# A change to a kernel

A Trainium2 kernel in Tile for eight cores. Each change is traced through the code before it is run; then its result is given, and at the end why.

## The inputs

From the reference program:

~~~python
kernel_name = 'mk_flamingo_gated_d1_seqx_r4_b3d528'
~~~

The reference program's inputs, by name, type and shape, before any split over the cores:

~~~text
x: bfloat16 [4, 512, 256]
ctx_1024: bfloat16 [4, 512, 256]
g_xattn: bfloat16 [1]
g_ffn: bfloat16 [1]
L0_xattn_W_kv: bfloat16 [256, 512]
L0_xattn_W_q: bfloat16 [256, 256]
L0_xattn_W_proj: bfloat16 [256, 256]
L0_xattn_b_proj: bfloat16 [256]
L0_ffn_gate_w: bfloat16 [8, 256]
L0_ffn_w_up: bfloat16 [8, 768, 256]
L0_ffn_w_down: bfloat16 [8, 256, 384]
L0_ffn_sg_gate: bfloat16 [384, 256]
L0_ffn_sg_up: bfloat16 [384, 256]
L0_ffn_sg_down: bfloat16 [256, 384]
~~~

## The kernel

This version passes the check below.

~~~python
import concourse.bass as bass
from concourse import bass_isa, mybir
from concourse.masks import make_identity
BF = mybir.dt.bfloat16
F32 = mybir.dt.float32
ALU = mybir.AluOpType
ACT = mybir.ActivationFunctionType
EPS = 1e-5
SUM_LO = 1e-25
SUM_HI = 1e30
CORES = ("core_a", "core_b", "hbm")
def input_shard_spec():
    return {
        "x": (("core_a", "core_b"), "hbm", None),
        "ctx_1024": (("core_a", "core_b"), None, None),
        "L0_ffn_w_up": (CORES, None, None),
        "L0_ffn_w_down": (CORES, None, None),
    }
def kernel(tc, ins, outs):
    with (
        tc.sbuf_pool(name="const", bufs=1) as cp,
        tc.sbuf_pool(name="work", bufs=2) as wp,
        tc.psum_pool(name="ps_s", bufs=2) as ps_s,
        tc.psum_pool(name="ps_acc", bufs=2) as ps_acc,
        tc.psum_pool(name="ps_w", bufs=2) as ps_w,
        tc.manual_schedule(engines={mybir.EngineType.PE, mybir.EngineType.Activation, mybir.EngineType.DVE, mybir.EngineType.Pool}),
    ):
        body(tc, ins, outs, cp, wp, ps_s, ps_acc, ps_w)
def body(tc, ins, outs, cp, wp, ps_s, ps_acc, ps_w):
    nc = tc.nc
    V, G, A, T, S = nc.vector, nc.gpsimd, nc.scalar, nc.tensor, nc.sync
    out = outs[0]
    n = 128
    def load(eng, shape, src, name):
        t = cp.tile(shape, BF, name=name)
        eng.dma_start(out=t[:], in_=src)
        return t
    x_src = ins["x"][0].rearrange("(t p) d -> p t d", p=128)
    ctx_src = ins["ctx_1024"][0].rearrange("(t p) d -> p t d", p=128)
    kv_src = ins["L0_xattn_W_kv"][:].rearrange("(t p) d -> p t d", p=128)
    x_sb = cp.tile([128, 2, 256], BF, name="x_sb")
    ctx_sb = cp.tile([128, 4, 256], BF, name="ctx_sb")
    wkv = cp.tile([128, 2, 512], BF, name="wkv")
    S.dma_start(out=x_sb[:, 0], in_=x_src[:, 0])
    A.dma_start(out=ctx_sb[:, 0:2], in_=ctx_src[:, 0:2])
    S.dma_start(out=wkv[:, :, 0:256], in_=kv_src[:, :, 0:256])
    A.dma_start(out=ctx_sb[:, 2:4], in_=ctx_src[:, 2:4])
    wq = load(S, [128, 2, 256], ins["L0_xattn_W_q"][:].rearrange("(t p) d -> p t d", p=128), "wq")
    S.dma_start(out=wkv[:, :, 256:512], in_=kv_src[:, :, 256:512])
    S.dma_start(out=x_sb[:, 1], in_=x_src[:, 1])
    up_e = load(S, [128, 6, 256], ins["L0_ffn_w_up"][0].rearrange("(t p) d -> p t d", p=128), "up_e")
    dn_e = load(S, [128, 2, 384], ins["L0_ffn_w_down"][0].rearrange("(t p) f -> p t f", p=128), "dn_e")
    gate_s = load(S, [128, 3, 256], ins["L0_ffn_sg_gate"][:].rearrange("(t p) d -> p t d", p=128), "gate_s")
    up_s = load(S, [128, 3, 256], ins["L0_ffn_sg_up"][:].rearrange("(t p) d -> p t d", p=128), "up_s")
    dn_s = load(S, [128, 2, 384], ins["L0_ffn_sg_down"][:].rearrange("(t p) f -> p t f", p=128), "dn_s")
    wp_sb = load(S, [128, 2, 256], ins["L0_xattn_W_proj"][:].rearrange("(t p) d -> p t d", p=128), "wp_sb")
    bp = load(S, [128, 256], ins["L0_xattn_b_proj"][:].partition_broadcast(128), "bp")
    xb = cp.tile([128, 2, 256], F32, name="xb")
    gw = cp.tile([128, 256], BF, name="gw")
    G.memset(gw[:], 0.0)
    S.dma_start(out=gw[0:8], in_=ins["L0_ffn_gate_w"][:])
    gg = cp.tile([128, 2], BF, name="gg")
    S.dma_start(out=gg[:, 0:1], in_=ins["g_xattn"][:].partition_broadcast(128))
    S.dma_start(out=gg[:, 1:2], in_=ins["g_ffn"][:].partition_broadcast(128))
    ident = cp.tile([128, 128], BF, name="ident")
    make_identity(nc, ident[:])
    nhalf = cp.tile([128, 2], F32, name="nhalf")
    G.memset(nhalf[:], -0.5)
    warm = cp.tile([128, 2], F32, name="warm")
    A.activation(out=warm[:], in_=nhalf[:], func=ACT.Exp)
    mask = cp.tile([128, 8], F32, name="mask")
    G.memset(mask[:], 1.0)
    G.affine_select(out=mask[:], in_=mask[:], compare_op=ALU.is_ge, fill=0.0, base=0, pattern=[[-16, 8]], channel_multiplier=1)
    G.affine_select(out=mask[:], in_=mask[:], compare_op=ALU.is_ge, fill=0.0, base=15, pattern=[[16, 8]], channel_multiplier=-1)
    maskb = cp.tile([128, 8], BF, name="maskb")
    G.tensor_copy(maskb[:], mask[:])
    zer = cp.tile([128, 512], BF, name="zer")
    V.memset(zer[:], 0.0)
    Vp = cp.tile([128, 4, 16, 32], BF, name="Vp")
    sf = cp.tile([128, 4, 512], F32, name="sf")
    pr = cp.tile([128, 4, 512], BF, name="pr")
    mx2 = cp.tile([128, 2, 512], F32, name="mx2")
    oT = cp.tile([128, 128], BF, name="oT")
    onesb = cp.tile([128, 128], BF, name="onesb")
    G.memset(onesb[:], 1.0)
    Va = cp.tile([128, 4, 16, 17], BF, name="Va")
    G.memset(Va[:, :, :, 16:17], 1.0)
    th = cp.tile([128, 2], F32, name="th")
    hth = cp.tile([128, 1], F32, name="hth")
    def rstd_of(mv, k):
        rs = wp.tile([128, 2], F32, name="rs")
        V.tensor_scalar(rs[:, 0:k], mv[:, 0:k, 1], EPS, None, ALU.add)
        G.tensor_tensor(rs[:, 0:k], rs[:, 0:k], nhalf[:, 0:k], ALU.pow)
        return rs
    xn = cp.tile([128, 2, 256], BF, name="xn")
    ln = {}
    def ln1a(t):
        st = wp.tile([128, 1, 6], F32, name="st")
        mv = wp.tile([128, 1, 2], F32, name="mv")
        V.bn_stats(st[:, 0], x_sb[:, t])
        V.bn_aggr(mv[:, 0], st[:, 0])
        ln[t] = mv, rstd_of(mv, 1)
    def ln1b(t):
        mv, rs1 = ln[t]
        V.tensor_scalar(xn[:, t], x_sb[:, t], mv[:, 0, 0:1], rs1[:, 0:1], ALU.subtract, ALU.mult)
    ctxT = cp.tile([128, 2, 512], BF, name="ctxT")
    def ctrans(kh):
        pt = ps_s.tile([128, 2, 2, 128], BF, name="pt", tag="s")
        for k in range(2):
            for c in range(2):
                T.transpose(pt[:, c, k], ctx_sb[:, 2 * kh + k, c * 128 : (c + 1) * 128], ident[:])
        A.copy(ctxT[:, :, kh * 256 : (kh + 1) * 256], pt[:].rearrange("p c k q -> p c (k q)"))
    xnT = cp.tile([128, 2, 256], BF, name="xnT")
    KT = cp.tile([128, 2, 512], BF, name="KT")
    QT = cp.tile([128, 2, 256], BF, name="QT")
    QTm = cp.tile([128, 2, 8, 256], BF, name="QTm")
    def kproj(g, lo, hi, eng):
        pk = ps_w.tile([128, 512], F32, name="pk", tag="w")
        for c in range(2):
            T.matmul(pk[:, lo:hi], lhsT=wkv[:, c, g * 128 : (g + 1) * 128], rhs=ctxT[:, c, lo:hi], start=c == 0, stop=c == 1)
        (A.copy if eng is A else V.tensor_copy)(KT[:, g, lo:hi], pk[:, lo:hi])
    def xtrans(t):
        pt = ps_w.tile([128, 2, 128], BF, name="pt", tag="w")
        for c in range(2):
            T.transpose(pt[:, c], xn[:, t, c * 128 : (c + 1) * 128], ident[:])
        V.tensor_copy(xnT[:, :, t * n : (t + 1) * n], pt[:])
    def qproj(g):
        pq = ps_acc.tile([128, n], F32, name="pq", tag="acc")
        for c in range(2):
            T.matmul(pq[:], lhsT=wq[:, c, g * 128 : (g + 1) * 128], rhs=xnT[:, c, 0:n], start=c == 0, stop=c == 1)
        return pq
    def qproj1():
        pq = ps_w.tile([128, 2, n], F32, name="pq1", tag="w")
        for g in range(2):
            for c in range(2):
                T.matmul(pq[:, g], lhsT=wq[:, c, g * 128 : (g + 1) * 128], rhs=xnT[:, c, n:], start=c == 0, stop=c == 1)
        V.tensor_copy(QT[:, :, n:], pq[:])
    def qmask(g, t, hq, eng, src=None):
        sl = slice(t * n, (t + 1) * n)
        src = QT[:, g, sl] if src is None else src[:]
        hs = slice(4 * hq, 4 * hq + 4)
        eng.tensor_tensor(QTm[:, g, hs, sl], src.unsqueeze(1).to_broadcast([128, 4, n]), maskb[:, hs].unsqueeze(2).to_broadcast([128, 4, n]), ALU.mult)
    def vproj(kk):
        pv = ps_w.tile([128, 2, 256], F32, name="pv", tag="w")
        for j in range(2):
            k = 2 * kk + j
            for c in range(2):
                T.matmul(pv[:, j], lhsT=ctxT[:, c, k * 128 : (k + 1) * 128], rhs=wkv[:, c, 256:512], start=c == 0, stop=c == 1)
        V.tensor_copy(Va[:, 2 * kk : 2 * kk + 2, :, 0:16], pv[:].rearrange("p j (h d) -> p j h d", d=16))
    pes = {}
    Os = [None, None]
    def sunit(ti, u, go=True):
        q, kh = divmod(u, 2)
        g, hq = divmod(q, 2)
        s = ps_s.tile([128, 2, 4, n], F32, name="s", tag="s")
        for j in range(2):
            k = 2 * kh + j
            T.matmul(s[:, j], lhsT=KT[:, g, k * 128 : (k + 1) * 128], rhs=QTm[:, g, 4 * hq : 4 * hq + 4, ti * n : (ti + 1) * n], start=True, stop=True)
        pes[ti, u] = s
        if go:
            eunit(ti, u)
    def eunit(ti, u):
        s = pes[ti, u]
        pe = wp.tile([128, 2, 4, n], BF, name="pe", bufs=8)
        A.activation(out=pe[:], in_=s[:], func=ACT.Exp, scale=0.25)
        pes[ti, u] = pe
    def pvunit(ti, q):
        if q == 0:
            Os[ti] = ps_acc.tile([128, 16, 17], F32, name="O", tag="acc")
        for hh in range(4):
            h = 4 * q + hh
            for k in range(4):
                T.matmul(Os[ti][:, h], lhsT=pes[ti, 2 * q + k // 2][:, k % 2, hh], rhs=Va[:, k, h], start=k == 0, stop=k == 3)
    mine = [cp.tile([128, 768], BF, name=f"mine{k}") for k in range(3)]
    wall = [cp.tile([128, 8, 768], BF, name=f"wall{k}") for k in range(3)]
    wsh = cp.tile([128, 3, 768], BF, name="wsh")
    ofin = [cp.tile([128, 256], BF, name=f"ofin{k}") for k in range(2)]
    oall = [cp.tile([128, 8, 256], BF, name=f"oall{k}") for k in range(2)]
    PIECES = [(0, 0, 128)] + [(1, lo, lo + 32) for lo in (0, 32, 64, 96)]
    gT = cp.tile([128, 2, 8], BF, name="gT")
    def wpiece(dst, gate, up, dn, ft, evac=True):
        pw = ps_w.tile([128, 6, 128], BF, name="pw", tag="w")
        for gu, src in ((0, gate), (1, up)):
            for c in range(2):
                T.transpose(pw[:, 2 * gu + c], src[:, ft, c * 128 : (c + 1) * 128], ident[:])
        for c in range(2):
            T.transpose(pw[:, 4 + c], dn[:, c, ft * 128 : (ft + 1) * 128], ident[:])
        if evac:
            V.tensor_copy(dst, pw[:].rearrange("p a b -> p (a b)"))
        return pw
    with tc.collective(
        replica_groups=[list(range(8))],
        shared_outs=[w[:] for w in wall] + [oall[k][lo:hi] for k, lo, hi in PIECES],
        sems=8,
    ) as cc:
        def own(ft):
            wpiece(mine[ft][:], up_e[:, 0:3], up_e[:, 3:6], dn_e, ft)
            inc = cc.remote_dma_broadcast_einops(wall[ft][:], mine[ft][:], remote_sem=cc.sems[ft], repeat="R p f -> S p R f")
            cc.wait_inc(cc.sems[ft], inc, acquire=[wall[ft][:]])
        def shared(ft, evac=True):
            return wpiece(wsh[:, ft], gate_s, up_s, dn_s, ft, evac)
        def shared_evac(ft, pw):
            V.tensor_copy(wsh[:, ft], pw[:].rearrange("p a b -> p (a b)"))
        def gates():
            pg = ps_w.tile([128, 2, 128], BF, name="pg", tag="w")
            for c in range(2):
                T.transpose(pg[:, c], gw[:, c * 128 : (c + 1) * 128], ident[:])
            V.tensor_copy(gT[:], pg[:, :, 0:8])
        x1s = [cp.tile([128, 256], F32, name=f"x1_{k}") for k in range(2)]
        xTs = [cp.tile([128, 2, n], BF, name=f"xT_{k}") for k in range(2)]
        accs = [cp.tile([128, 256], F32, name=f"acc_{k}") for k in range(2)]
        combs = [cp.tile([128, 8], F32, name=f"comb_{k}") for k in range(2)]
        tmp = {}
        def check(ti):
            sums = Os[ti][:, :, 16]
            cl = wp.tile([128, 16], F32, name="cl")
            V.tensor_scalar(cl[:], sums, SUM_LO, SUM_HI, ALU.max, ALU.min)
            bad = wp.tile([128, 16], BF, name="bad")
            V.tensor_tensor(bad[:], cl[:], sums, ALU.not_equal)
            tmp["bad", ti] = bad
        def flag(ti):
            pn = ps_w.tile([128, 16], F32, name="pn", tag="w")
            T.matmul(pn[:], lhsT=onesb[:], rhs=tmp["bad", ti][:], start=True, stop=True)
            fl = wp.tile([1, 1], mybir.dt.int32, name="fl")
            V.tensor_reduce(fl[:], pn[0:1, :], axis=mybir.AxisListType.X, op=ALU.max)
            tmp["fl", ti] = fl
        def guard(ti):
            reg = nc.values_load(tmp["fl", ti][0:1, 0:1], engines=[mybir.EngineType.PE, mybir.EngineType.Activation, mybir.EngineType.DVE, mybir.EngineType.Pool])
            with tc.If(reg != 0):
                exact(ti, tmp[ti])
        def exact(ti, On):
            ps = ps_w.tile([128, 512], F32, name="ps", tag="w")
            V.memset(Vp[:], 0.0)
            V.tensor_copy(Vp[:, :, :, 0:17], Va[:])
            for q in range(4):
                g, hq = divmod(q, 2)
                for k in range(4):
                    T.matmul(ps[:], lhsT=KT[:, g, k * 128 : (k + 1) * 128], rhs=QTm[:, g, 4 * hq : 4 * hq + 4, ti * n : (ti + 1) * n], start=True, stop=True)
                    V.tensor_copy(sf[:, k], ps[:])
                V.tensor_tensor(mx2[:], sf[:, 0:2], sf[:, 2:4], ALU.max)
                V.tensor_tensor(mx2[:, 0], mx2[:, 0], mx2[:, 1], ALU.max)
                G.partition_all_reduce(mx2[:, 1], mx2[:, 0], 128, bass_isa.ReduceOp.max)
                V.tensor_tensor(sf[:], sf[:], mx2[:, 1].unsqueeze(1).to_broadcast([128, 4, 512]), ALU.subtract)
                A.activation(out=sf[:], in_=sf[:], func=ACT.Tanh, scale=0.125)
                V.tensor_scalar(sf[:], sf[:], -1.0, 1.0, ALU.mult, ALU.add)
                V.reciprocal(sf[:], sf[:])
                V.tensor_scalar(pr[:], sf[:], 2.0, -1.0, ALU.mult, ALU.add)
                for k in range(4):
                    T.matmul(ps[:], lhsT=Vp[:, k, 4 * q : 4 * q + 4], rhs=pr[:, k], start=k == 0, stop=k == 3)
                for h in range(4):
                    V.tensor_copy(oT[32 * h : 32 * h + 32], ps[32 * h : 32 * h + 32, h * n : (h + 1) * n])
                pt = ps[:, 0:128].rearrange("p (h d) -> p h d", d=32)
                T.matmul(ps[:, 0:128], lhsT=oT[:], rhs=ident[:], start=True, stop=True)
                rx = wp.tile([128, 4, 1], F32, name="rx")
                V.reciprocal(rx[:], pt[:, :, 16:17])
                V.tensor_tensor(On[:, q * 64 : (q + 1) * 64].rearrange("p (h d) -> p h d", d=16), pt[:, :, 0:16], rx[:].to_broadcast([n, 4, 16]), ALU.mult)
        def mid1r(ti):
            rec = wp.tile([128, 16, 1], F32, name="rec")
            V.reciprocal(rec[:], Os[ti][:, :, 16:17])
            tmp[ti] = rec
        def mid1(ti):
            O = Os[ti]
            rec = tmp[ti]
            On = wp.tile([128, 256], BF, name="On")
            V.tensor_tensor(On[:].rearrange("p (h d) -> p h d", d=16), O[:, :, 0:16], rec[:].to_broadcast([n, 16, 16]), ALU.mult)
            tmp[ti] = On
        def copyT(ti, dst, src):
            (V.tensor_copy if ti == 0 else A.copy)(dst, src)
        def mid1b(ti):
            pt = ps_w.tile([128, 2, 128], BF, name="pt2", tag="w")
            for c in range(2):
                T.transpose(pt[:, c], tmp[ti][:, c * 128 : (c + 1) * 128], ident[:])
            OnT = wp.tile([128, 2, n], BF, name="OnT")
            copyT(ti, OnT[:], pt[:])
            tmp[ti] = OnT
        def mid2(ti):
            pp = ps_w.tile([128, 256], F32, name="pp", tag="w")
            for c in range(2):
                T.matmul(pp[:], lhsT=tmp[ti][:, c], rhs=wp_sb[:, c], start=c == 0, stop=c == 1)
            x1 = x1s[ti]
            V.scalar_tensor_tensor(x1[:], pp[:], th[:, 0:1], xb[:, ti], ALU.mult, ALU.add)
        def mid2s(ti):
            x1 = x1s[ti]
            st2 = wp.tile([128, 1, 6], F32, name="st2")
            mv2 = wp.tile([128, 1, 2], F32, name="mv2")
            V.bn_stats(st2[:, 0], x1[:])
            V.bn_aggr(mv2[:, 0], st2[:, 0])
            rs2 = rstd_of(mv2, 1)
            tmp[ti] = mv2, rs2
        def mid2b(ti):
            mv2, rs2 = tmp[ti]
            x1 = x1s[ti]
            xn2 = wp.tile([128, 256], BF, name="xn2")
            V.tensor_scalar(xn2[:], x1[:], mv2[:, 0, 0:1], rs2[:, 0:1], ALU.subtract, ALU.mult)
            tmp[ti] = xn2
        def mid3(ti):
            pt = ps_w.tile([128, 2, 128], BF, name="pt3", tag="w")
            for c in range(2):
                T.transpose(pt[:, c], tmp[ti][:, c * 128 : (c + 1) * 128], ident[:])
            V.tensor_copy(xTs[ti][:], pt[:])
        def mid4(ti):
            pl = ps_w.tile([128, 8], F32, name="pl", tag="w")
            for c in range(2):
                T.matmul(pl[:], lhsT=xTs[ti][:, c], rhs=gT[:, c], start=c == 0, stop=c == 1)
            m8 = wp.tile([128, 8], F32, name="m8")
            V.max(m8[:], pl[:])
            nb = wp.tile([128, 1], F32, name="nb")
            V.tensor_scalar(nb[:], m8[:, 0:1], m8[:, 1:2], -0.5, ALU.add, ALU.mult)
            sel = wp.tile([128, 8], F32, name="sel")
            V.tensor_scalar(sel[:], pl[:], m8[:, 1:2], hth[:], ALU.is_ge, ALU.mult)
            sg = wp.tile([128, 8], F32, name="sg")
            A.activation(out=sg[:], in_=pl[:], func=ACT.Tanh, bias=nb[:])
            tmp[ti] = sg, sel
        def mid4b(ti):
            sg, sel = tmp[ti]
            V.scalar_tensor_tensor(combs[ti][:], sg[:], 1.0, sel[:], ALU.add, ALU.mult)
        order = [(8, f) for f in range(3)] + [(e, f) for e in range(8) for f in range(3)]
        order[3:11] = [(0, 0), (0, 1), (1, 0), (1, 1), (0, 2), (1, 2), (2, 0), (2, 1)]
        Ys = {}
        pend = []
        def W(e, f):
            return wsh[:, f] if e == 8 else wall[f][:, e]
        def gu_mm(ti, us, big):
            ug = g_mm(ti, us, big)
            u_mm(ti, ug)
            return ug
        def g_mm(ti, us, big=True):
            m = 4 if big else 2
            gu = (ps_s if big else ps_w).tile([128, 2, m, n], F32, name="gu", tag="s" if big else "w")
            for ui, (e, f) in enumerate(us):
                w = W(e, f)
                for k in range(2):
                    T.matmul(gu[:, 0, ui], lhsT=w[:, k * 128 : (k + 1) * 128], rhs=xTs[ti][:, k], start=k == 0, stop=k == 1)
            return us, gu
        def u_mm(ti, ug):
            us, gu = ug
            for ui, (e, f) in enumerate(us):
                w = W(e, f)
                for k in range(2):
                    r = xTs[ti][:, k]
                    T.matmul(gu[:, 1, ui], lhsT=w[:, 256 + k * 128 : 256 + (k + 1) * 128], rhs=r, start=k == 0, stop=k == 1)
        def silu(ug):
            us, gu = ug
            nu = len(us)
            h1 = wp.tile([128, 4, n], F32, name="h1", bufs=3)
            A.activation(out=h1[:, :nu], in_=gu[:, 0, :nu], func=ACT.Silu)
            return us, gu, h1
        def mul(ug):
            us, gu, h1 = ug
            nu = len(us)
            hh = wp.tile([128, 4, n], BF, name="hh", bufs=4)
            V.tensor_tensor(hh[:, :nu], h1[:, :nu], gu[:, 1, :nu], ALU.mult)
            return us, hh
        def silu_t(ug):
            us, gu = ug
            nu = len(us)
            tt = wp.tile([128, 4, n], F32, name="tt")
            A.activation(out=tt[:, :nu], in_=gu[:, 0, :nu], func=ACT.Tanh, scale=0.5)
            return us, gu, tt
        def mul_t(ug):
            us, gu, tt = ug
            nu = len(us)
            hh = wp.tile([128, 4, n], BF, name="hh", bufs=4)
            h1 = wp.tile([128, 4, n], F32, name="h1", bufs=3)
            V.scalar_tensor_tensor(h1[:, :nu], tt[:, :nu], 1.0, gu[:, 0, :nu], ALU.add, ALU.mult)
            V.scalar_tensor_tensor(hh[:, :nu], h1[:, :nu], 0.5, gu[:, 1, :nu], ALU.mult, ALU.mult)
            return us, hh
        def y_unit(ti, uh):
            us, hh = uh
            for ui, (e, f) in enumerate(us):
                if f == 0:
                    odd = e in (1, 3, 5)
                    Ys[ti, e] = (ps_w if odd else ps_acc).tile([128, 256], F32, name="Y", tag="w" if odd else "acc")
                T.matmul(Ys[ti, e][:], lhsT=hh[:, ui], rhs=W(e, f)[:, 512:768], start=f == 0, stop=f == 2)
                if f == 2:
                    pend.append((ti, e))
        def flush():
            while pend:
                ti, e = pend.pop(0)
                base, w = (x1s[ti], th[:, 1:2]) if e == 8 else (accs[ti], combs[ti][:, e : e + 1])
                dst = ofin[ti] if e == 7 else accs[ti]
                V.scalar_tensor_tensor(dst[:], Ys[ti, e][:], w, base[:], ALU.mult, ALU.add)
        def fin(ti):
            dst = out.rearrange("b (h t) d -> t (b h) d", h=2)
            for j, (k, lo, hi) in enumerate(PIECES):
                if k == ti:
                    inc = cc.remote_dma_broadcast_einops(oall[k][lo:hi], ofin[k][lo:hi], remote_sem=cc.sems[3 + j], repeat="R p f -> S p R f")
                    cc.wait_inc(cc.sems[3 + j], inc, acquire=[oall[k][lo:hi]])
                    S.dma_start(out=dst[k * n + lo : k * n + hi], in_=oall[k][lo:hi])
        def spin(k):
            dm = ps_acc.tile([128, 512], F32, name="dm", tag="acc")
            for _ in range(k):
                T.matmul(dm[:], lhsT=zer[:, 0:128], rhs=zer[:], start=True, stop=True)
        spin(6)
        ln1a(0)
        ln1b(0)
        ctrans(0)
        ctrans(1)
        xtrans(0)
        kproj(0, 0, 256, A)
        pq = qproj(0)
        kproj(0, 256, 512, A)
        qmask(0, 0, 0, V, pq)
        pq1 = qproj(1)
        V.tensor_copy(QT[:, 1, 0:n], pq1[:])
        sunit(0, 0)
        qmask(0, 0, 1, V, pq)
        sunit(0, 1)
        ln1a(1)
        kproj(1, 0, 512, V)
        ln1b(1)
        qmask(1, 0, 0, G)
        qmask(1, 0, 1, G)
        sunit(0, 2)
        vproj(0)
        sunit(0, 3)
        vproj(1)
        xtrans(1)
        sunit(0, 4)
        sunit(0, 5)
        own(0)
        pvunit(0, 0)
        qproj1()
        sunit(0, 6)
        for g in range(2):
            for hq in range(2):
                qmask(g, 1, hq, V if g + hq == 0 else G)
        pvunit(0, 1)
        own(1)
        sunit(0, 7)
        A.activation(out=th[:], in_=gg[:], func=ACT.Tanh)
        G.tensor_scalar(hth[:], th[:, 1:2], 0.5, None, ALU.mult)
        for t in range(2):
            G.tensor_scalar(xb[:, t], bp[:], th[:, 0:1], None, ALU.mult)
            G.tensor_tensor(xb[:, t], xb[:, t], x_sb[:, t], ALU.add)
        gates()
        own(2)
        sunit(1, 0)
        pvunit(0, 2)
        sunit(1, 1)
        pvunit(0, 3)
        check(0)
        mid1r(0)
        sunit(1, 2)
        flag(0)
        mid1(0)
        p0 = shared(0, False)
        guard(0)
        mid1b(0)
        shared_evac(0, p0)
        sunit(1, 3)
        mid2(0)
        mid2s(0)
        pvunit(1, 0)
        sunit(1, 4)
        shared(1)
        sunit(1, 5)
        pvunit(1, 1)
        sunit(1, 6)
        mid2b(0)
        mid3(0)
        p2 = shared(2, False)
        mid4(0)
        shared_evac(2, p2)
        sunit(1, 7)
        pvunit(1, 2)
        mid4b(0)
        u0 = silu_t(gu_mm(0, order[0:3], True))
        groups = [order[i : i + 4] for i in range(3, 27, 4)]
        pvunit(1, 3)
        g0 = silu(gu_mm(0, groups[0], True))
        u0 = mul_t(u0)
        check(1)
        mid1r(1)
        mid1(1)
        g1 = silu(gu_mm(0, groups[1], True))
        y_unit(0, u0)
        h0 = mul(g0)
        flag(1)
        flush()
        y_unit(0, h0)
        g2 = silu(gu_mm(0, groups[2], True))
        guard(1)
        mid1b(1)
        h1 = mul(g1)
        y_unit(0, h1)
        g3 = silu(gu_mm(0, groups[3], True))
        h2 = mul(g2)
        flush()
        mid2(1)
        h3 = mul(g3)
        y_unit(0, h2)
        mid2s(1)
        g4 = silu(gu_mm(0, groups[4], True))
        flush()
        mid2b(1)
        h4 = mul(g4)
        y_unit(0, h3)
        g5 = silu(gu_mm(0, groups[5], True))
        mid3(1)
        flush()
        h5 = mul(g5)
        y_unit(0, h4)
        a = silu(gu_mm(1, order[0:3], True))
        flush()
        prev = mul(a)
        y_unit(0, h5)
        for i, us in enumerate(groups[:5]):
            g = silu(gu_mm(1, us, True))
            flush()
            if i == 0:
                fin(0)
            if i == 1:
                mid4(1)
            cur = mul(g)
            if i == 1:
                mid4b(1)
            y_unit(1, prev)
            prev = cur
        e0 = silu(gu_mm(1, order[23:26], True))
        flush()
        e0 = mul(e0)
        e1 = mul(silu(gu_mm(1, order[26:27], False)))
        y_unit(1, prev)
        flush()
        y_unit(1, e0)
        flush()
        y_unit(1, e1)
        flush()
        fin(1)
~~~

## The check

Each version is built for the chip and then run in the instruction-level simulator with its race detector on. The run must end, and the outputs must be finite and agree with the reference within bounds. A version can fail by a data race, a semaphore race, a deadlock, NaN or inf, wrong values, a read of memory that it has not written, or a refusal by the build. The simulator fills memory that was never written with NaN and refuses most reads of bytes that still belong to an earlier tile. Tile gives a tile its slot at its first write; tiles of one tag take their slots in the order in which the code first writes them, while other ready work may be reordered; a deadlock over slots is found when the kernel is built. The race detector takes semaphore waits and drains, with what follows from them, as order. Queue order serves between TensorE's matmuls and transposes, except in the row-tile case below; on another engine it does not order a compute instruction's write after an earlier compute instruction's read, whatever the distance. It also counts as data races, when nothing orders them, two engines on one PSUM bank and 32-partition quadrant, reads included; two matmuls from different row tiles of one tiling mode into one bank and quadrant; and two Pool instructions in which different Q7 cores both read or both write the same 16 partitions, the cores being counted from each operand's start partition. A wait on an engine's compute instruction covers its earlier compute instructions. Most reads of SBUF or PSUM bytes last written under another tensor's name are refused, padding included.

## Change 1, to the kernel above

~~~diff
--- before.py
+++ after.py
@@ -321,9 +321,8 @@
         def W(e, f):
             return wsh[:, f] if e == 8 else wall[f][:, e]
         def gu_mm(ti, us, big):
-            ug = g_mm(ti, us, big)
-            u_mm(ti, ug)
-            return ug
+            us, gu = g_mm(ti, us, big)
+            return us, gu, u_mm(ti, (us, gu))
         def g_mm(ti, us, big=True):
             m = 4 if big else 2
             gu = (ps_s if big else ps_w).tile([128, 2, m, n], F32, name="gu", tag="s" if big else "w")
@@ -334,16 +333,22 @@
             return us, gu
         def u_mm(ti, ug):
             us, gu = ug
+            ums = []
             for ui, (e, f) in enumerate(us):
                 w = W(e, f)
                 for k in range(2):
                     r = xTs[ti][:, k]
-                    T.matmul(gu[:, 1, ui], lhsT=w[:, 256 + k * 128 : 256 + (k + 1) * 128], rhs=r, start=k == 0, stop=k == 1)
+                    um = T.matmul(gu[:, 1, ui], lhsT=w[:, 256 + k * 128 : 256 + (k + 1) * 128], rhs=r, start=k == 0, stop=k == 1)
+                    ums.append(um)
+            return ums
+        def free_of(act, ums):
+            for um in ums:
+                tc.declare_no_dep(from_inst=act.ins, to_inst=um.ins, reason="the activation reads the gate half, the matmul writes the up half")
         def silu(ug):
-            us, gu = ug
+            us, gu, ums = ug
             nu = len(us)
             h1 = wp.tile([128, 4, n], F32, name="h1", bufs=3)
-            A.activation(out=h1[:, :nu], in_=gu[:, 0, :nu], func=ACT.Silu)
+            free_of(A.activation(out=h1[:, :nu], in_=gu[:, 0, :nu], func=ACT.Silu), ums)
             return us, gu, h1
         def mul(ug):
             us, gu, h1 = ug
@@ -352,10 +357,10 @@
             V.tensor_tensor(hh[:, :nu], h1[:, :nu], gu[:, 1, :nu], ALU.mult)
             return us, hh
         def silu_t(ug):
-            us, gu = ug
+            us, gu, ums = ug
             nu = len(us)
             tt = wp.tile([128, 4, n], F32, name="tt")
-            A.activation(out=tt[:, :nu], in_=gu[:, 0, :nu], func=ACT.Tanh, scale=0.5)
+            free_of(A.activation(out=tt[:, :nu], in_=gu[:, 0, :nu], func=ACT.Tanh, scale=0.5), ums)
             return us, gu, tt
         def mul_t(ug):
             us, gu, tt = ug
~~~

### Trace

1. The diff, hunk by hunk.
 - `gu_mm` now returns `us, gu, u_mm(ti, (us, gu))`, three values instead of two.
 - `u_mm` collects each up-half matmul handle in `ums`. Its writes stay on `gu[:, 1, ui]`, tag "s" or "w".
 - New `free_of(act, ums)` calls `tc.declare_no_dep(from_inst=act.ins, to_inst=um.ins, ...)` for each handle.
 - `silu` unpacks three values and frees its Silu activation (reads `gu[:, 0, :nu]`, writes `h1`).
 - `silu_t` does the same for the Tanh activation (writes `tt`).
 - No pool, shape, semaphore or index changes.

2. Does the plumbing hold? `g_mm` still returns `us, gu`, so `us, gu = g_mm(ti, us, big)` unpacks two. Every call of `silu` and `silu_t` takes its argument straight from `gu_mm`: `u0`, `g0` to `g5`, `a`, the loop's `g`, `e0` and `e1`. `mul` and `mul_t` receive `(us, gu, h1)` or `(us, gu, tt)`, as before. `len(ums)` is 2·nu: 6 for `order[0:3]`, 8 for a group, 2 for `order[26:27]`. Arity closes. No operand changes, so engine legality is unaffected.

3. What edge is given up? In program order, PE issues the gate matmuls into `gu[:, 0]`, then the up matmuls into `gu[:, 1]`, and the activation is traced after both. `from_inst` is the activation and `to_inst` the earlier matmul, so the declaration reads as: the activation need not wait for the up matmuls. The gate matmuls are not in `ums`, so the true read-after-write on `gu[:, 0]` stays. A wait on the last gate matmul covers PE instructions up to it, and the up matmuls come after it. Hence once the edge is gone, activation and up matmuls may overlap.

4. Is overlap harmless for the big form, first trip `gu_mm(0, order[0:3], True)`? The tile is `[128, 2, 4, 128]` F32. One half is 4·128·4 = 2048 bytes, exactly one bank per partition; the tile covers 4096 bytes, two banks. Slots are padded to banks, so `gu[:, 0]` is bank b and `gu[:, 1]` is bank b+1. With nu = 3 the Tanh reads bytes 0 to 1535 of bank b, and the up matmuls write bytes 2048 to 3583, in bank b+1. The Trainium skill's PSUM page puts the collision hazard at bank and 32-partition quadrant, and measured different banks as clean. The suspicion closes here.

5. Middle trips: groups of four units, nu = 4. Silu reads bytes 0 to 2047 of bank b; up matmuls fill 2048 to 4095 in bank b+1. `e0` with `order[23:26]` is nu = 3, also big. All of these remain disjoint by bank.

6. Last trip: `e1 = mul(silu(gu_mm(1, order[26:27], False)))`. Here `m = 2` and the pool is `ps_w`. The tile is `[128, 2, 2, 128]` F32: one half is 2·128·4 = 1024 bytes, the whole tile 2048 bytes, a single bank. `gu[:, 0, 0]` occupies bytes 0 to 511 and `gu[:, 1, 0]` bytes 1024 to 1535 of that same bank. Both use 128 partitions, so all four quadrants are shared. The stated reason, gate half against up half, speaks of bytes; it does not separate banks here.

7. Does anything else order the Silu of `e1` against its two up matmuls? PE issues gate k=0, gate k=1, up k=0, up k=1.
 - The Silu's remaining PE need is gate k=1, which precedes the up matmuls and so covers neither.
 - Its other need is the `h1` slot. With `bufs=3`, and `h1` tiles in order `groups[2]`, `groups[3]`, `groups[4]`, `e0`, `e1`, the slot comes from `groups[3]`; that waits on an earlier `mul` on DVE, which waited on an earlier unit's up matmuls.
 - The preceding ACT work is `e0`'s Silu, itself released from `e0`'s up matmuls; in any case these lie before `e1`'s gates on PE.
 - In the other direction, the up matmuls need `xTs[1]`, `wall[2]` and the "w" slot, none produced by this Silu.
 No path orders the pair either way.

8. Does the later consumer rescue it? `mul` reads `gu[:, 1, :nu]` and `h1`, so DVE waits for both the up matmuls and the Silu. That orders both before the multiply, not against each other. The byte values could still be right, but the check counts a ScalarE read and a TensorE write on one bank and quadrant as a race, and the PSUM page says the chip reports such a pair as a collision whichever columns are touched.

9. Remaining places. `mul_t` reads `gu[:, 0]` and `gu[:, 1]` on DVE after both producers, with its edges kept. Slot reuse of "s" and "w" tiles still waits on all accessors, since only activation-to-up pairs were named. The up half's `start=True` clears written-bits of its bank, not data; in `e1` the gate group is already complete, so its sum survives. No value fault or cyclic wait arises.

10. Weighing: the two-bank tiles are safe, but the single-bank tile of `e1` loses the edge that kept ScalarE off a bank TensorE is writing. What might spare it is a builder that keeps the same-bank dependency despite the declaration, which the printed lines do not show. The forecast is a data race, as a PSUM bank conflict, between the Silu of `order[26:27]` and its up matmuls.

Verdict before the run: it fails with a data race (chance of passing: 10 in 100).

### Result

The version failed with a data race.

~~~text
concourse.bass_interp.WorkerRaceCondition: Worker process crashed during simulation: 1 (exit code 1), 2 (exit code 1), 3 (exit code 1), 4 (exit code 1), 5 (exit code 1), 6 (exit code 1), 7 (exit code 1), 8 (exit code 1)
Worker 1 raised bass_rust.PsumBankConflict: PSUM bank conflict (core 0): Activation READ(gu_1262) and the earlier PE WRITE(gu_1262) both use PSUM bank 7, partitions 0-31, and nothing orders them: the earlier instruction is PE instruction #1036 and engine Activation is only synchronized with PE instructions through #1032. Two engines may not access one 2048-byte PSUM bank within the same 32-partition quadrant at the same time, reads included and whether or not their bytes overlap (here partitions 0-127 on PE and 0-127 on Activation): the bank is one single-ported RAM per partition and the hardw [cut]
Prior Instruction I-1266 :  PE Matmult out=[dt.float32@gu_1262_set+256:[[512, 128], [1, 128]]] in=[dt.bfloat16@xT_1_195_set+128:[[256, 128], [1, 128]], dt.bfloat16@wall2_182_set+5760:[[6144, 128], [1, 128]]] start_tensor_calc=False stop_tensor_calc=True tile_size=(128, 128) tile_position=(0, 0) ldweights=False  update:S[PE_88]+=2 layer=timed_kernel
Current Instruction I-1268 : ACT Activation wait:S[PE_88]>=588 out=[dt.float32@h1_1267_set:[[512, 128], [1, 128]]] in=[dt.float32@gu_1262_set:[[512, 128], [1, 128]], 0, 1, 0] func=ActivationFunctionType.Silu  update:S[Activation_88]++1 layer=timed_kernel
Prior Instruction Traceback:
File "kernel.py", line 28, in kernel
body(tc, ins, outs, cp, wp, ps_s, ps_acc, ps_w)
File "kernel.py", line 528, in body
~~~

## Trying a fix

Steps 6 and 7 found it: `gu_1262` is the one-bank tile of `order[26:27]`. Offset +256 and wall2 +5760 (7·768 + 384) name its k=1 up matmul, #1036; Silu I-1268 is synchronized only through #1032. The repair keeps this tile's edges.

~~~diff
--- before.py
+++ after.py
@@ -323,5 +323,6 @@
         def gu_mm(ti, us, big):
             us, gu = g_mm(ti, us, big)
-            return us, gu, u_mm(ti, (us, gu))
+            ums = u_mm(ti, (us, gu))
+            return us, gu, ums if big else []
         def g_mm(ti, us, big=True):
             m = 4 if big else 2
~~~

With an empty list `free_of` declares nothing for the small tile, so its Silu waits for both up matmuls again. The big tiles have their halves in separate banks; `mul`, `mul_t` and slot reuse keep their own waits. No tile or instruction is added, so PSUM stays at eight banks. The remaining risk is a freed wait on which some other access relied; no such access is visible. Chance of passing: 92 in 100.

The patched version passed the check.

The run confirms the forecast: the check passes, and no freed wait proved needed in the simulator. The patched version was not run on a chip. The patch cures the fault. It gives up only the overlap between the Silu of `order[26:27]` and that tile's two up matmuls. The big tiles have their halves in separate banks, and no other call passes `big` as False, so there is no further place to mend.

## Why change 1 failed

The deciding rule is the check's: two engines may not use one PSUM bank in the same 32-partition quadrant unordered, reads included, whether or not their bytes overlap. Before the change, the Silu's own dependency on the up matmuls into its tile kept it behind them.

A chip would be harmed too if the accesses overlapped: the Trainium skill's PSUM page records `PSUM_COLLISION` for TensorE writes against ScalarE reads, disjoint columns included, with wrong data read.

The trace in hindsight. The forecast of a data race was right. Step 6 decided it by finding both halves of the `m = 2` tile in one bank, and step 7 by finding no other order between the Silu and the up matmuls. Both hold. Step 10 left open whether the builder would keep the same-bank dependency despite `declare_no_dep`; the message settles that it does not. The patched version bears out steps 4 and 5 in the simulator.

To carry over. When a declared non-dependency frees one engine's access to a PSUM tile from another engine's access to another part of it, work out the bank and the quadrants of each part for every shape the helper builds. Within one bank and quadrant disjoint bytes do not suffice: something else must then order the two accesses.
